# A change to a kernel

A Trainium2 kernel in Tile. Each change is traced through the code before it is run; then its result is given, and at the end why.

## The inputs

From the reference program:

~~~python
kernel_name = 'mk_cond_resid_d4_seqx_r4_9d0153'
~~~

The reference program's inputs, by name, type and shape:

~~~text
x: float32 [32, 64, 1024]
itok_B_78_3631: int32 [32]
itok_B_0_15: int32 [32]
itok_B_1_14: int32 [32]
itok_B_2_6: int32 [32]
L0_cond_log_dt: float32 [64]
L0_cond_C: float32 [64, 64, 2]
L0_cond_log_A_real: float32 [64, 64]
L0_cond_A_imag: float32 [64, 64]
L0_cond_D: float32 [64]
L1_cond_weight: float32 [16, 1024, 1024]
L2_cond_weight: float32 [16, 1024, 1024]
L3_cond_W_gate: float32 [2752, 1024]
L3_cond_W_up: float32 [2752, 1024]
L3_cond_W_down: float32 [1024, 2752]
L3_cond_A_gate: float32 [1, 16, 16, 1024]
L3_cond_B_gate: float32 [1, 16, 2752, 16]
L3_cond_A_up: float32 [1, 16, 16, 1024]
L3_cond_B_up: float32 [1, 16, 2752, 16]
L3_cond_A_down: float32 [1, 16, 16, 2752]
L3_cond_B_down: float32 [1, 16, 1024, 16]
~~~

## The kernel

This version passes the check below. Parts that the changes do not touch are left out, as marked.

~~~python
import math
from collections import deque
from contextlib import ExitStack
import concourse.bass as bass
import concourse.tile as tile
from concourse import mybir
from concourse._compat import with_exitstack
F32 = mybir.dt.float32
I32 = mybir.dt.int32
AF = mybir.ActivationFunctionType
ALU = mybir.AluOpType
PE = mybir.EngineType.PE
SP = mybir.EngineType.SP
DVE = mybir.EngineType.DVE
ACT = mybir.EngineType.Activation
POOL = mybir.EngineType.Pool
P = 128
B, H, L = 32, 64, 1024
NS = 64
KT = L // P
NCK = 4
BC = B // NCK
TC = BC * H
F = 2752
FM = F // (2 * P)
FH = FM * P
REST = P // 2
BLOCKS = ((0, 2), (2, 6), (6, FM))
MB = 4
MG = 2
NG = FM // MG
EARLY = 16
FIRST_LOADS = 8
ROTATING = 9
HA = 4
SEG = 2
TH = TC // 2
KH = KT // 2
TQ, KQ = TH // 2, KH // 2
QP = KQ * P
R = 16
S = 32
NE = 16
GROUPS = (4, 4, 8, 8, 8, 8, 8, 8, 8)
HG = max(GROUPS)
LQ = 32
KROW = P + L
TWO_PI = 2.0 * math.pi
MAGIC = 1.5 * 2.0**23
# ... lines 50 to 54 left out
PI_IN = 3.1415925
CO_LVAL = 0
CO_SEL = CO_LVAL + 2 * LQ
CO_HALF = CO_SEL + LQ
CO_SGN = CO_HALF + 1
CO_POS = CO_SGN + 1
CO_R = CO_POS + KT
CO_OFF = CO_R + 1
CO_BM = CO_OFF + FM + 1
CO_N = CO_BM + 2 * H
# ... lines 65 to 90 left out
):
    nc = tc.nc
    cpool = ctx.enter_context(tc.tile_pool(name="cpool", bufs=1))
    xpool = ctx.enter_context(tc.tile_pool(name="xpool", bufs=2))
    wpool = ctx.enter_context(tc.tile_pool(name="wpool", bufs=ROTATING))
    psum = ctx.enter_context(
        tc.tile_pool(name="psum", bufs=8, space=bass.MemoryType.PSUM)
    )
    dpool = ctx.enter_context(
        tc.tile_pool(name="dpool", bufs=1, space=bass.MemoryType.DRAM)
    )
    def ps_tile(name):
        return psum.tile([P, 512], F32, tag="ps", name=name)
    cst = cpool.tile([P, CO_N], F32, tag="cst", name="cst")
    bmask = cst[:, CO_BM : CO_BM + 2 * H]
    def x_tile(c):
        return xpool.tile([P, KT, TC], F32, tag="x", name=f"x{c}")
    ctx.enter_context(tc.manual_schedule(engines={PE}))
    place = x_tile("_early")
    xs = [x_tile(0)]
    first = ExitStack()
    epool = first.enter_context(tc.tile_pool(name="epool", bufs=1, side="right"))
    early = [epool.tile([P, L], F32, tag=f"e{i}", name=f"early{i}") for i in range(EARLY)]
    early += [
        place[:, i : i + L // TC].rearrange("p k t -> p (k t)")
        for i in range(0, KT, L // TC)
    ]
    cd = dpool.tile([NCK - 1, P, H // HA, HA * KT * BC], F32, tag="cd", name="cd")
    ids_sb = cpool.tile([1, 3 * B], I32, tag="ids", name="ids_sb")
    nc.sync.dma_start(ids_sb, ids)
    loads = []
    def layers(c):
        for b in range(c * BC, (c + 1) * BC + 1):
            if b < (c + 1) * BC:
                yield 0, b
            if b > c * BC:
                yield 1, b - 1
    def adapter_id(layer, b, last):
        with ExitStack() as after:
            if len(last) > 3:
                after.enter_context(tc.issue_after(last[-4]))
            return nc.values_load(
                ids_sb[0:1, layer * B + b : layer * B + b + 1],
                engines=[SP],
                min_val=0,
                max_val=NE - 1,
            )
    def load_weight(e, layer, b, kt, own):
        name = f"wa{layer}_{b}_{kt}"
        wt = early.pop(0) if own else wpool.tile([P, L], F32, tag="w", name=name)
        w = (w1, w2)[layer]
        load = nc.sync.dma_start(wt, w[bass.ds(e, 1), kt].rearrange("e p f -> p (e f)"))
        return wt, load.ins
    own = {3 * i + 2 for i in range(len(early))}
    held = {}
    def first_weights():
        rotating = [k for k in range(3 * len(early)) if k not in own][:ROTATING]
        last, at_ = [], None
        for k in sorted([*own, *rotating]):
            layer, b = list(layers(0))[k // KT]
            if at_ != k // KT:
                at_, e = k // KT, adapter_id(layer, b, last)
                last.append(None)
            held[k], last[-1] = load_weight(e, layer, b, k % KT, k in own)
            yield
    def weights():
        k = 0
        for layer, b in (at_ for c in range(NCK) for at_ in layers(c)):
            e = None
            for kt in range(KT):
                if k in held:
                    yield held.pop(k)
                else:
                    if e is None:
                        e = adapter_id(layer, b, loads)
                        loads.append(None)
                    wt, loads[-1] = load_weight(e, layer, b, kt, False)
                    yield wt
                k += 1
    stream = weights()
    before = first_weights()
    def fetch(ha):
        for _ in range(FIRST_LOADS if ha == 0 else 1):
            next(before, None)
    convolution(tc, cst, consts, xt, xf, ssm, lens, xs[0], cd, ps_tile, fetch)
    for _ in before:
        pass
    came = {}
    later = deque()
    def fill(us):
        while later and later[0][0] <= us:
            cost, f = later.popleft()
            us -= cost
            f()
    def flush():
        while later:
            later.popleft()[1]()
    def bring(c, quarters):
        if quarters[0] == 0:
            xs.append(x_tile(c))
            with tc.issue_after(done_first[0]):
                nc.sync.dma_start(xs[c], xt[:, c])
        n = H // HA // 4
        for q in quarters:
            t = wpool.tile([P, n * HA, KT * BC], F32, tag="w", name=f"cv{c}_{q}")
            with tc.issue_after(done_first[0]):
                nc.sync.dma_start(
                    t.rearrange("p i k -> p (i k)"),
                    cd[c - 1, :, q * n : (q + 1) * n].rearrange("p g e -> p (g e)"),
                )
            came[q] = t
    def take(c, quarters):
        n, half = H // 4, KT * BC // 2
        for q in quarters:
            t = came.pop(q)
            for i in (0, 1):
                def add(q=q, t=t, i=i):
                    rows_ = slice(i * half, (i + 1) * half)
                    xv = xs[c].rearrange("p k (b h) -> p (k b) h", h=H)
                    xv = xv[:, rows_, q * n : (q + 1) * n]
                    nc.vector.tensor_add(xv, xv, t.rearrange("p i k -> p k i")[:, rows_])
                later.append((1.0, add))
    il = cpool.tile([P, 3 * NCK], I32, tag="il", name="il")
    nc.sync.dma_start(il, ids_lora)
    rowf = cpool.tile([P, 3 * NCK], F32, tag="rowf", name="rowf")
    nc.vector.tensor_scalar(
        rowf, il, float(R), cst[:, CO_R : CO_R + 1], ALU.mult, ALU.add
    )
    rows_half = cpool.tile([P, NCK, 2], I32, tag="rowh", name="rows_half")
    nc.vector.tensor_copy(rows_half.rearrange("p c t -> p (c t)"), rowf[:, NCK:])
    rows = cpool.tile([P, NCK, FM + 1], I32, tag="rows", name="rows")
    for c in range(NCK):
        nc.vector.tensor_scalar(
            rows[:, c, :],
            cst[:, CO_OFF : CO_OFF + FM + 1],
            rowf[:, c : c + 1],
            None,
            ALU.add,
        )
    ypool = ctx.enter_context(tc.tile_pool(name="ypool", bufs=1, reuse_waits="tile"))
    def adapter(layer, b):
        c, lo = b // BC, (b % BC) * H
        acc = ps_tile(f"pa{layer}_{b}")
        for kt in range(KT):
            wt = next(stream)
            for s in range(2):
                for i in range(4):
                    nc.tensor.matmul(
                        acc[i * S : (i + 1) * S, s * 256 : (s + 1) * 256],
                        xs[c][:, kt, lo + s * S : lo + (s + 1) * S],
                        wt[:, i * 256 : (i + 1) * 256],
                        start=(kt == 0 and s == 0),
                        stop=(kt == KT - 1),
                        skip_group_check=True,
                    )
        y = ypool.tile([P, 512], F32, tag="y", name=f"y{layer}_{b}")
        nc.vector.transpose(y, acc)
        cols = xs[c][:, :, lo : lo + H].rearrange("p k (s t) -> p k s t", t=S)
        nc.vector.tensor_add(cols, cols, y.rearrange("p (s k t) -> p k s t", s=2, t=S))
    def adapters(c):
        for layer, b in layers(c):
            yield adapter(layer, b)
    for _ in adapters(0):
        pass
    done_first = [loads[-1]]
    first.close()
    ctx.enter_context(tc.manual_schedule(engines={DVE, ACT}))
    hpool = ctx.enter_context(tc.tile_pool(name="hpool", bufs=1, reuse_waits="tile"))
    gpool = ctx.enter_context(tc.tile_pool(name="gpool", bufs=2, reuse_waits="tile"))
    def gather(t, table, at_):
        nc.gpsimd.indirect_dma_start(
            out=t,
            out_offset=None,
            in_=table,
            in_offset=bass.IndirectOffsetOnAxis(ap=at_, axis=0),
        )
    def b_rows(c, piece):
        t = gpool.tile([P, 4, P], F32, tag="bgu", name=f"bgu_{c}_{piece}")
        gather(t.rearrange("p g f -> p (g f)"), bgu, rows[:, c, piece : piece + 1])
        return t
    apool = ctx.enter_context(
        tc.tile_pool(name="apool", bufs=MB // MG, side="right", reuse_waits="tile")
# ... lines 273 to 275 left out
    qpool = [phase.enter_context(
        tc.tile_pool(name="qpool", bufs=1, side="right", reuse_waits="tile")
    )]
    sums = [dpool.tile([7, P, 4 * QP], F32, tag=f"sums{i}", name=f"sums{i}") for i in range(2 * NG)]
    parts = [dpool.tile([4, P, 3 * QP], F32, tag=f"parts{i}", name=f"parts{i}") for i in range(2 * NG)]
    cols = []
    def columns(table, c, n, name):
        raw = gpool.tile([P, BC, n, R], F32, tag="raw", name=f"raw_{name}", bufs=1)
        for b in range(BC):
            with ExitStack() as after:
                if len(cols) > 3:
                    after.enter_context(tc.issue_after(cols[-4]))
                e = nc.values_load(
                    ids_sb[0:1, 2 * B + c * BC + b : 2 * B + c * BC + b + 1],
                    engines=[POOL],
                    min_val=0,
                    max_val=NE - 1,
                )
            load = nc.gpsimd.dma_start(
                raw[:, b], table[bass.ds(e, 1)].rearrange("e p n r -> (e p) n r")
            )
            cols.append(load.ins)
        def in_order():
            t = gpool.tile([P, n, BC, R], F32, tag="at", name=f"at_{name}", bufs=1)
            nc.scalar.copy(t, raw.rearrange("p b n r -> p n b r"))
            return t.rearrange("p n b r -> p n (b r)")
        return in_order
    FIRST, SECOND = slice(0, P // 2), slice(P // 2, P)
    tms = {}
    for name in "gu":
        tms[name] = hpool.tile([P, 2 * H], F32, tag=f"tm_{name}", name=f"tm_{name}")
    rest1 = hpool.tile([P, TC], F32, tag="rest1", name="rest1")
    rest2 = hpool.tile([P, 2, TH], F32, tag="rest2", name="rest2")
    def pair(j):
        return slice(2 * R * j, 2 * R * (j + 1))
# ... lines 311 to 323 left out
    def low_rank_down(at, acts, name, tv, last):
        v = gpool.tile([P, 2 * H], F32, tag="tv", name=f"tv_{name}", bufs=2)
        ps = low_rank(at, len(acts), lambda i: acts[i], name)
        nc.vector.tensor_mul(v, ps, bmask)
        if tv is not None:
            nc.vector.tensor_add(v, v, tv)
        if last:
            for j in range(BC // 2):
                t = rest2[pair(j % 2), j // 2, 2 * H * (j % 2) :][:, : 2 * H]
                nc.vector.tensor_copy(t, v[pair(j)])
        return v
    def expand(bt, name, groups):
# ... lines 336 to 347 left out
        lt = gpool.tile([P, 4, TC], F32, tag="lt", name=f"lt_{name}", bufs=1)
        def take_over():
            for j, ps in enumerate(banks):
                nc.scalar.copy(
                    lt[:, :n, 2 * H * j : 2 * H * (j + 1)],
                    ps[:, : n * 2 * H].rearrange("p (i t) -> p i t", i=n),
                )
        return lt, take_over
    def sides(a11, a12, a21, a22, s1, s2, s3, s4):
        nc.vector.tensor_add(s1, a21, a22)
        nc.vector.tensor_sub(s2, s1, a11)
        nc.vector.tensor_sub(s3, a11, a21)
        nc.vector.tensor_sub(s4, a12, s2)
        return a11, a12, s4, a22, s1, s2, s3
    def stationary(w, n, s):
        a11, a12, a21, a22 = (w[i][:, k, :n, :] for i in (0, 1) for k in (0, 1))
        s1, s2, s4 = (s[:, i, :n, :] for i in range(3))
        return sides(a11, a12, a21, a22, s1, s2, a21, s4)
    def moving(b11, b12, b21, b22, t1, t2, t3, t4):
        nc.vector.tensor_sub(t1, b12, b11)
        nc.vector.tensor_sub(t2, b22, t1)
        nc.vector.tensor_sub(t3, b22, b12)
        nc.vector.tensor_sub(t4, b21, t2)
        return b11, b21, b22, t4, t1, t2, t3
    def low_rank_of(c, gi, g):
        name = f"{c}_{gi}_{g}"
        lt, copy = expand(b_rows(c, 2 * gi + g), name, [("gu"[g], i) for i in range(4)])
        return lt.rearrange("p (i m) t -> p i m t", i=2), copy
    def halves_sides(gi, g, m):
        name = f"{gi}_{g}_{m}"
        wt = []
        for i in (0, 1):
            t = wpool.tile([P, 2, KH, P], F32, tag="w", name=f"wf{i}_{name}")
            nc.sync.dma_start(
                t.rearrange("p k s f -> p (k s f)"), (wg, wu)[g][i, MG * gi + m]
            )
            wt.append(t)
        st = qpool[0].tile([P, 3, KH, P], F32, tag=f"s{m}", name=f"s_{name}")
        return wt, st, stationary(wt, KH, st)
    def halves(c, gi, g, o, xb, sides0, behind, also=lambda: None):
        name = f"{c}_{gi}_{g}"
        lt, copy_lt = low_rank_of(c, gi, g)
        wts, sts, sides_of = ([x] for x in sides0)
        def kept(q):
            src = [
                [wts[m][0] for m in range(MG)],
                [wts[m][1] for m in range(MG)],
                [sts[m][:, 0:2] for m in range(MG)],
                [sts[m][:, 2:3] for m in range(MG)],
            ][q]
            n = 1 if q == 3 else 2
            t = qpool[0].tile([P, 2, 4, KQ, P], F32, tag="kept", name=f"kept{q}_{name}", bufs=2)
            a11, a12, a21, a22 = (
                src[m][:, :, k * KQ : (k + 1) * KQ, :] for m in range(MG) for k in range(2)
            )
            sides(a11, a12, a21, a22, *(t[:, :n, i] for i in range(4)))
            nc.gpsimd.dma_start(
                sums[2 * gi + g][2 * q : 2 * q + n].rearrange("j p e -> p j e"),
                t[:, :n].rearrange("p j i k f -> p j (i k f)"),
            )
        def kept_parts():
            d = parts[2 * gi + g]
            for lo, n, at_ in ((0, 1, [wts[m][1][:, 0:1] for m in range(MG)]), (1, 3, sts)):
                to = d[lo : lo + n].rearrange("j p e -> p j e")
                nc.gpsimd.dma_start(
                    to[:, :, : 2 * QP], at_[0][:, :n].rearrange("p j k f -> p j (k f)")
                )
                nc.gpsimd.dma_start(
                    to[:, :, 2 * QP :],
                    at_[1][:, :n, KQ:].rearrange("p j k f -> p j (k f)"),
                )
        for m in range(MG):
            ws = sides_of[m]
            def product(ps, j, start):
                for kt in range(KH):
                    nc.tensor.matmul(
                        ps,
                        ws[j][:, kt, :],
                        xb[j][:, kt, :],
                        start=start and kt == 0,
                        stop=kt == KH - 1,
                        skip_group_check=True,
                    )
            pa, pb, pc = (ps_tile(f"pf{i}_{name}_{m}")[:, :TH] for i in range(3))
            c11, c12, c21, c22 = (
                o[:, i, m, t * TH : (t + 1) * TH] for i in (0, 1) for t in (0, 1)
            )
            u, v = (
                gpool.tile([P, 2 * TQ], F32, tag=f"u{i}", name=f"u{i}_{name}_{m}", bufs=1)
                for i in range(2)
            )
            product(pa, 0, True)
            nc.scalar.copy(u, pa)
            product(pb, 5, True)
            nc.scalar.copy(v, pb)
            nc.vector.tensor_add(u, v, u)
            if m == 0:
                copy_lt()
                for at_, x in zip((wts, sts, sides_of), halves_sides(gi, g, 1)):
                    at_.append(x)
                kept_parts()
                also()
            else:
                fill(1.3)
            product(pc, 6, True)
            nc.vector.tensor_add(c22, pc, u)
            if m == 1:
                fill(1.3)
            product(pb, 4, True)
            nc.vector.tensor_add(c22, pb, c22)
            kept(2 * m)
            product(pa, 1, False)
            nc.scalar.copy(c11, pa)
            product(pb, 2, False)
            nc.vector.tensor_add(c12, pb, u)
            kept(2 * m + 1)
            product(pc, 3, False)
            nc.vector.tensor_add(c21, pc, u)
            o_m = o[:, :, m]
            nc.vector.tensor_add(o_m, o_m, lt[:, :, m])
        return behind()
    def quarters(c, gi, g, o, xb, _, behind, also=lambda: None):
        name = f"{c}_{gi}_{g}"
        lt, copy_lt = low_rank_of(c, gi, g)
        at_sums = {0: 0, 1: 1, 6: 2, 3: 3, 4: 4, 5: 5, 2: 6}
        at_parts = {6: 0, 4: 1, 5: 2, 2: 3}
        raw = {0: 0, 1: 1, 3: 2}
        def load(js):
            bs, as_ = [], []
            for j in js:
                t = wpool.tile([P, 3, KQ, P], F32, tag="w", name=f"wb{j}_{name}")
                src = wq[2 * gi + g, raw[j]] if j in raw else parts[2 * gi + g][at_parts[j]]
                nc.sync.dma_start(t.rearrange("p i k f -> p (i k f)"), src)
                bs.append(t)
            for j in js:
                t = wpool.tile([P, 4, KQ, P], F32, tag="w", name=f"wa{j}_{name}")
                nc.sync.dma_start(
                    t.rearrange("p i k f -> p (i k f)"), sums[2 * gi + g][at_sums[j]]
                )
                as_.append(t)
            return [
                [b[:, 0], b[:, 1], a[:, 3], b[:, 2], a[:, 0], a[:, 1], a[:, 2]]
                for a, b in zip(as_, bs)
            ]
        def unit(js, start, mid, copies=None):
            n = len(js)
            ws = load(js)
            def product(ps, i, start):
                for w, j, to in zip(ws, js, range(n)):
                    for k in range(KQ):
                        nc.tensor.matmul(
                            ps[:, to * TQ : (to + 1) * TQ],
                            w[i][:, k, :],
                            xb[:, j, SLOT[i], k, :],
                            start=start and k == 0 and to == 0,
                            stop=k == KQ - 1,
                            skip_group_check=True,
                        )
            js_ = "".join(map(str, js))
            banks = [ps_tile(f"pq{i}_{name}_{js_}")[:, : n * TQ] for i in range(4)]
            pa, pb, pc, pd = banks
            t = gpool.tile([P, 4, 2 * TQ], F32, tag="t", name=f"t_{name}_{js_}", bufs=1)
            c11, c12, c21, c22 = (t[:, i, : n * TQ] for i in range(4))
            u, v = (
                gpool.tile([P, 2 * TQ], F32, tag=f"u{i}", name=f"u{i}_{name}_{js_}", bufs=1)[
                    :, : n * TQ
                ]
                for i in range(2)
            )
            fill(start)
            product(pa, 0, True)
            nc.scalar.copy(u, pa)
            product(pb, 5, True)
            nc.scalar.copy(v, pb)
            if copies:
                copies()
            nc.vector.tensor_add(u, v, u)
            product(pc, 6, True)
            nc.vector.tensor_add(c22, pc, u)
            product(pd, 4, True)
            nc.vector.tensor_add(c22, pd, c22)
            if callable(mid):
                mid()
            else:
                fill(mid)
            product(pa, 1, False)
            nc.scalar.copy(c11, pa)
            product(pc, 3, False)
            nc.vector.tensor_add(c21, pc, u)
            product(pd, 2, False)
            nc.vector.tensor_add(c12, pd, u)
            return [
                t[:, :, i * TQ : (i + 1) * TQ].rearrange("p (m q) n -> p m q n", m=2)
                for i in range(n)
            ]
        def quarter(t):
            return [
                t[:, i, :, q * TH : (q + 1) * TH].rearrange("p m (q n) -> p m q n", q=2)
                for i in (0, 1)
                for q in (0, 1)
            ]
        add = nc.vector.tensor_add
        c11, c12, c21, c22 = quarter(o)
        l11, l12, _, _ = quarter(lt)
        (p1,) = unit((0,), 0.9, 0.0, copy_lt)
        nc.scalar.copy(c12, p1)
        also()
        add(c11, p1, l11)
        p6, p7 = unit((5, 6), 1.3, 1.3)
        add(c12, c12, p6)
        add(c21, c12, p7)
        def l12_():
            add(c12, c12, l12)
            fill(0.6)
        p5, p4 = unit((4, 3), 0.5, l12_)
        add(c22, c21, p5)
        add(c21, c21, p4)
        add(c12, c12, p5)
        p2, p3 = unit((1, 2), 0.0, lambda: add(o[:, 1], o[:, 1], lt[:, 1]))
        add(c11, c11, p2)
        add(c12, c12, p3)
        return behind()
    def gated(c, gi, xb, sides0, between, behind):
        f = quarters if c else halves
        act = apool.tile([P, 2, MG, TC], F32, tag="act", name=f"act_{c}_{gi}")
        sides0 = f(c, gi, 0, act, xb, sides0, lambda: c or halves_sides(gi, 1, 0))
        between(2 * gi)
        def silu():
            for i in (0, 1):
                nc.scalar.activation(act[:, i], act[:, i], AF.Silu)
        up = gpool.tile([P, 2, MG, TC], F32, tag="cu", name=f"up_{c}_{gi}", bufs=1)
        sides0 = f(c, gi, 1, up, xb, sides0, behind, silu)
        act_d = apool.tile([P, MG, 4, TH], F32, tag="actd", name=f"actd_{c}_{gi}")
        ab = []
        def times_up(i):
            nc.vector.tensor_mul(act[:, i], act[:, i], up[:, i])
        def moving_act(m):
            a = act[:, :, m]
            q = [a[:, h, t * TH : (t + 1) * TH] for h in (0, 1) for t in (0, 1)]
            ab.append(moving(*q, *(act_d[:, m, j] for j in range(4))))
        for i in (0, 1):
            later.append((1.2, lambda i=i: times_up(i)))
        for m in range(MG):
            later.append((1.7, lambda m=m: moving_act(m)))
        return act, ab, sides0
    def rest(c):
        bt = b_rows(c, 2 * NG)
        wts, pss = [], []
        def load():
            i = len(wts)
            wt = wpool.tile([P, KT, P], F32, tag="w", name=f"wr{i}_{c}")
            nc.sync.dma_start(wt.rearrange("p k f -> p (k f)"), wr[i])
            wts.append(wt)
        def products():
            i = len(pss)
            ps = ps_tile(f"pr{i}_{c}")
            for kt in range(KT):
                nc.tensor.matmul(
                    ps,
                    wts[i][:, kt, :],
                    xs[c][:, kt, :],
                    start=(kt == 0),
                    stop=(kt == KT - 1),
                )
            pss.append(ps)
        load()
        if c == 0:
            products()
            nc.scalar.copy(rest1, pss[0])
            yield
        load()
        yield
        if c:
            products()
            nc.scalar.copy(rest1, pss[0])
        yield
        products()
        lt, copy = expand(bt, f"{c}_rest", (("g", 0), ("u", 1), ("u", 2), ("g", 2)))
        copy()
        nc.vector.tensor_add(lt[:, 0], lt[:, 0], rest1)
        nc.vector.tensor_add(lt[:, 1], pss[1], lt[:, 1])
        nc.scalar.activation(rest1, lt[:, 0], AF.Silu)
        nc.vector.tensor_mul(rest1, rest1, lt[:, 1])
        load()
        products()
        v, up = lt[:, 2], lt[:, 3]
        nc.vector.tensor_add(v, pss[2], v)
        nc.scalar.copy(up[SECOND], v[FIRST])
        a = rest2.rearrange("p i t -> p (i t)")
        nc.gpsimd.memset(a[FIRST], 0.0)
        nc.scalar.activation(a[SECOND], v[SECOND], AF.Silu)
        nc.vector.tensor_mul(a[SECOND], a[SECOND], up[SECOND])
        yield
    SLOT = (0, 2, 3, 6, 4, 5, 1)
    def prepare(c, name, at):
        x_c = xs[c]
        ps = low_rank(at, KT, lambda i: x_c[:, i, :], f"{name}_{c}")
        nc.vector.tensor_mul(tms[name], ps, bmask)
    def moving_of(c):
        x_c = xs[c]
        xq = [
            x_c[:, k * KH : (k + 1) * KH, t * TH : (t + 1) * TH]
            for k in (0, 1)
            for t in (0, 1)
        ]
        if c == 0:
            xd = qpool[0].tile([P, 7, KH, TH], F32, tag="xd", name=f"xd_{c}")
            for i, q in enumerate((0, 2, 3)):
                nc.scalar.copy(xd[:, 4 + i], xq[q])
            xb = moving(*xq, *(xd[:, i] for i in range(4)))
            return (xd[:, 4], xd[:, 5], xd[:, 6], *xb[3:])
        xd = qpool[0].tile([P, 7, 7, KQ, TQ], F32, tag="xd", name=f"xd_{c}")
        def q_of(k, t):
            q = xq[2 * k + t].rearrange("p (k s) (t n) -> p k t s n", k=2, t=2)
            return [q[:, i] for i in (0, 1)]
        def at_(j):
            return [xd[:, j, 2 * i : 2 * i + 2] for i in (0, 1)]
        def halves_of(i):
            b11, b12, b21, b22 = (q_of(k, t)[i] for k in (0, 1) for t in (0, 1))
            moving(b11, b12, b21, b22, *(at_(j)[i] for j in (4, 5, 6, 3)))
            for j, q in zip(range(3), (b11, b21, b22)):
                nc.scalar.copy(at_(j)[i], q)
        b11, b12, b21, b22, t1, t2, t4 = (xd[:, :, i] for i in range(7))
        return (
            xd,
            lambda: halves_of(0),
            lambda: halves_of(1),
            lambda: (
                nc.vector.tensor_sub(t1, b12, b11),
                nc.vector.tensor_sub(t2, b22, t1),
                nc.vector.tensor_sub(b12, b22, b12),
            ),
            lambda: nc.vector.tensor_sub(t4, b21, t2),
        )
    kept_back = []
    def store():
        while kept_back:
            c, h = kept_back.pop()
            for ht in (h, h + KH):
                nc.scalar.dma_start(out[c, ht], xs[c][:, ht, :])
    def ffn(c, xb, sides0, others):
        x_c = xs[c]
        more_come = c + 1 < NCK
        def other(us=0.0):
            if more_come:
                fill(us)
                next(others, None)
        def between(i):
            if i > 2:
                if i == 3:
                    flush()
                other(5.0)
            elif more_come and i < 2:
                store()
                bring(c + 1, (2 * i, 2 * i + 1))
                take(c + 1, (2 * i, 2 * i + 1))
        left = rest(c)
        if c == 0:
            next(left)
        tv = None
        for block, (m0, m1) in enumerate(BLOCKS):
            last = m1 == FM
            n = 2 * (m1 - m0) + (0 if block else 2)
            at = columns(ad[:, block, :, :n], c, n, f"d{block}_{c}")
            todo = deque((h, s0) for h in range(KH) for s0 in range(m0, m1, SEG))
            down = {}
            def down_sides():
                nonlocal sides0
                if not todo:
                    if c == 0 and not last and sides0 is None:
                        sides0 = halves_sides(m1 // MG, 0, 0)
                    return
                h, s0 = todo.popleft()
                name = f"{c}_{block}_{h}_{s0}"
                wt = wpool.tile([P, 2, 2, SEG, P], F32, tag="w", name=f"wd_{name}")
                nc.sync.dma_start(
                    wt.rearrange("p i k s f -> p (i k s f)"), wd[h, s0 // SEG]
                )
                st = gpool.tile([P, 3, SEG, P], F32, tag="s", name=f"s_{name}")
                down[h, s0] = stationary([wt[:, 0], wt[:, 1]], SEG, st)
            acts, ab = [], []
            groups = range(m0 // MG, m1 // MG)
            for gi in groups:
                end = gi == groups[-1]
                def behind():
                    if end:
                        down_sides()
                    elif c == 0:
                        return halves_sides(gi + 1, 0, 0)
                act, ab_, sides0 = gated(c, gi, xb, sides0, between, behind)
                acts.append(act)
                ab.append(ab_)
                if end:
                    flush()
                    if block:
                        other()
                else:
                    between(2 * gi + 1)
            if block == 0:
                next(left)
                between(1)
                next(left)
                flush()
            for _ in left:
                pass
            at = at()
            down_sides()
            if block == 0:
                wl = gpool.tile([P, KH, 3, P], F32, tag="cu", name=f"wm_{c}", bufs=1)
                nc.sync.dma_start(wl[:, :, :2], wd_tile)
                nc.vector.tensor_sub(wl[:, :, 2], wl[:, :, 0], wl[:, :, 1])
            if c == 0 and last:
                phase.close()
                qpool[0] = ctx.enter_context(
                    tc.tile_pool(name="qpool1", bufs=1, side="right", reuse_waits="tile")
                )
            ab = [x for ab_ in ab for x in ab_]
            tiles = [act[:, :, m] for act in acts for m in range(MG)]
            ins = [act[:, i, :] for i in (0, 1) for act in tiles]
            if last:
                wl = gpool.tile([P, 2, 2, L // 2], F32, tag="lt", name=f"wl_{c}", bufs=1)
                for t in (0, 1):
                    wl_t = wl[:, t].rearrange("p i f -> p (i f)")
                    gather(wl_t[FIRST], bd, rows_half[FIRST, c, t : t + 1])
                    with tc.issue_after(done_first[0]):
                        nc.sync.dma_start(wl_t[SECOND], wd_rest)
                if more_come:
                    table = columns(ag, c + 1, KT, f"g_{c + 1}")
            elif block == 0:
                ins += [rest1, rest2.rearrange("p i t -> p (i t)")]
            for h in range(KH):
                name = f"{c}_{block}_{h}"
                if last and h > 1 and more_come:
                    prepare(c + 1, "gu"[h - 2], ready)
                banks = [ps_tile(f"po{j}_{name}") for j in range(4)]
                home = {0: 0, 5: 1, 6: 2, 4: 3, 1: 4, 3: 5, 2: 6}
                pss = [banks[home[j] // 2][:, home[j] % 2 * TH :][:, :TH] for j in range(7)]
                for s0 in range(m0, m1, SEG):
                    end = s0 + SEG == m1
                    ws = down.pop((h, s0))
                    tails = {}
                    if block == 0:
                        w = [wl[:, h, i] for i in range(3)]
                        tails = {1: (w[0], 0), 3: (w[1], 0), 4: (w[1], 1), 2: (w[2], 1)}
                    elif end and last:
                        if h == 0:
                            nc.vector.tensor_sub(wl[:, 1, 0], wl[:, 1, 0], wl[:, 1, 1])
                        w = [[wl[:, t, i, h * P : (h + 1) * P] for i in (0, 1)] for t in (0, 1)]
                        tails = {1: (w[0][0], 0), 3: (w[0][1], 0), 4: (w[1][1], 1), 2: (w[1][0], 1)}
                    for j in (0, 5, 6, 4, 1, 3, 2):
                        terms = [(ws[j][:, i, :], ab[s0 - m0 + i][j]) for i in range(SEG)]
                        if j in tails:
                            w, t = tails[j]
                            a = rest2[:, t] if last else rest1[:, t * TH : (t + 1) * TH]
                            terms.insert(SEG if s0 == m0 else 0, (w, a))
                        for i, term in enumerate(terms):
                            nc.tensor.matmul(
                                pss[j],
                                *term,
                                start=(s0 == m0 and i == 0 and home[j] % 2 == 0),
                                stop=(end and i == len(terms) - 1),
                                skip_group_check=True,
                            )
                    down_sides()
                    if s0 == m0 and (block == 1 or (last and h == 0)):
                        other()
                    if h == 0 and s0 == m0:
                        tv = low_rank_down(at, ins, f"d{block}_{c}", tv, last)
                    if s0 == m0 and last and h and more_come:
                        if h < KH - 1:
                            ready = table()
# ... lines 819 to 821 left out
                u = gpool.tile([P, 3, TH], F32, tag="t", name=f"uo_{name}", bufs=1)
                p1, p2, p3, p4, p5, p6, p7 = pss
                x11, x12, x21, x22 = (
                    x_c[:, h + i * KH, t * TH : (t + 1) * TH] for i in (0, 1) for t in (0, 1)
                )
                u1, u2, u3 = (u[:, i] for i in range(3))
                add = nc.vector.tensor_add
                nc.scalar.copy(u1, p1)
                store()
                add(x11, p2, x11)
                add(u2, p6, u1)
                add(u3, p7, u2)
                add(x22, p5, x22)
                add(x12, p5, x12)
                add(x21, p4, x21)
                add(x12, p3, x12)
                if last and h == KH - 1 and more_come:
                    steps[KH]()
                add(x22, x22, u3)
# ... lines 841 to 843 left out
                if last:
                    kept_back.append((c, h))
                if (block == 1 and h < KH - 1) or (last and h == 0):
                    other()
                if last and h == 0 and more_come:
                    steps = moving_of(c + 1)
        if not more_come:
            store()
        return steps[0] if more_come else None
    for name in "gu":
        prepare(0, name, columns(ag if name == "g" else au, 0, KT, f"{name}_0")())
    sides0 = halves_sides(0, 0, 0)
    xb = moving_of(0)
    for c in range(NCK):
        xb = ffn(c, xb, sides0, adapters(c + 1) if c + 1 < NCK else iter(()))
        sides0 = None
def convolution(tc, cst, consts, xt, xf, ssm, lens, x0, cd, ps_tile, fetch):
    nc = tc.nc
    with ExitStack() as ctx:
        s1 = ctx.enter_context(tc.tile_pool(name="s1", bufs=1))
        s2 = ctx.enter_context(tc.tile_pool(name="s2", bufs=2))
        s3 = ctx.enter_context(tc.tile_pool(name="s3", bufs=3))
        dram = ctx.enter_context(
            tc.tile_pool(name="kdram", bufs=1, space=bass.MemoryType.DRAM)
        )
        par = s1.tile([P, 6, H], F32, tag="par", name="par")
        nc.sync.dma_start(par, ssm)
        nc.sync.dma_start(cst, consts)
        ln = s1.tile([P, B], I32, tag="len", name="ln")
        nc.sync.dma_start(ln, lens.partition_broadcast(P))
        nc.sync.dma_start(x0, xt[:, 0])
        aim, cre, cim, dskip = (par[:, i, :] for i in range(2, 6))
        n_small = [0]
        def small():
            n_small[0] += 1
            return s1.tile([P, H], F32, tag=f"sm{n_small[0]}", name=f"sm{n_small[0]}")
        def col(i):
            return cst[:, i : i + 1]
        def tt(o, a, b, op):
            nc.vector.tensor_tensor(o, a, b, op)
            return o
        def reduced(theta, k):
            nc.vector.tensor_scalar(k, theta, 1.0 / TWO_PI, MAGIC, ALU.mult, ALU.add)
            nc.vector.tensor_scalar(k, k, MAGIC, None, ALU.subtract)
            for part in (C1, C2, C3):
                nc.vector.scalar_tensor_tensor(theta, k, -part, theta, ALU.mult, ALU.add)
            nc.vector.tensor_scalar(theta, theta, PI_IN, -PI_IN, ALU.min, ALU.max)
            return theta
        def cosine(o, r, k):
            nc.scalar.activation(k, r, AF.Abs)
            nc.scalar.activation(o, k, AF.Sin, scale=-1.0, bias=col(CO_HALF))
        def exponential(v):
            n = v.shape[1]
            def new(name, dtype=F32):
                return s1.tile([P, n], dtype, tag=f"ex{name}", name=f"ex{name}")
# ... lines 899 to 915 left out
        def big(g, tag, pool, pairs):
            n = GROUPS[g]
            t = pool.tile([P, (1 + pairs) * HG * LQ], F32, tag=f"b{tag}", name=f"b{tag}{g}")
            if pairs:
                return t[:, : 2 * n * LQ].rearrange("p (i h l) -> p i h l", i=2, h=n)
            return t[:, : n * LQ].rearrange("p (h l) -> p h l", h=n)
        def over_l(g, ap):
            h0, n = sum(GROUPS[:g]), GROUPS[g]
            return ap[:, h0 : h0 + n].unsqueeze(2).to_broadcast([P, n, LQ])
        def powers(g, v, pool, tag):
            o = big(g, tag, pool, True)
            for i in range(2):
                at_ = cst[:, CO_LVAL + i * LQ : CO_LVAL + (i + 1) * LQ]
                at_ = at_.unsqueeze(1).to_broadcast([P, GROUPS[g], LQ])
                nc.gpsimd.tensor_tensor(o[:, i], over_l(g, v), at_, ALU.mult)
            return o
        sized, made = [], []
        def sizes(g):
            rho = powers(g, x, s2, "rho")
            done = nc.scalar.activation(rho, rho, AF.Exp)
            sized.append(done.ins)
            return rho
# ... lines 938 to 986 left out
        kps = dram.tile([H, KROW], F32, tag="kp", name="kp")
        zero = s1.tile([H, P], F32, tag="zero", name="zero")
        nc.gpsimd.memset(zero, 0.0)
        nc.gpsimd.dma_start(kps[:, :P], zero)
        def kernels(g):
# ... lines 992 to 1025 left out
            ks = s2.tile([LQ, HG, LQ], F32, tag="ks", name=f"ks{g}")
# ... lines 1027 to 1032 left out
        def convolve(kp, row, ha, between):
            uf = s3.tile([P, HA, KT, B], F32, tag="uf", name=f"uf{ha}", bufs=2)
            nc.sync.dma_start(uf, xf[:, ha : ha + HA])
            fetch(ha)
            tmp = s2.tile([P, HA, KT * B], F32, tag="tmp", name=f"tmp{ha}")
            for i in range(0, HA, 2):
                hk = s3.tile([P, 2, L], F32, tag="hk", name=f"hk{ha + i}")
# ... lines 1040 to 1070 left out
            co = s1.tile([P, NCK - 1, HA * KT, BC], F32, tag="co", name=f"co{ha}")
# ... lines 1072 to 1078 left out
        lnf = s1.tile([P, B], F32, tag="lnf", name="lnf")
        mask = s1.tile([P, KT, B], F32, tag="mask", name="mask")
# ... lines 1081 to 1091 left out
            def more():
                if len(ready) < min(g + 3, len(GROUPS)):
                    ready.append(kernels(len(ready)))
# ... lines 1095 to 1110 left out
def _layouts(np, v):
    cont = np.ascontiguousarray
    x = v["x"]
    xt = x.reshape(NCK, TC, KT, P).transpose(3, 0, 2, 1)
    xf = x.reshape(B, H, KT, P)[..., ::-1].transpose(3, 1, 2, 0)
    def states(a):
        return np.concatenate([a.T, a.T])
# ... lines 1118 to 1129 left out
    def adapters(w):
        w = w.reshape(NE, KT, 4, S, KT, P)
        return w.transpose(0, 4, 5, 2, 1, 3).reshape(NE, KT, P, L)
    def halves(w, axis):
        w = np.moveaxis(w, axis, 0)
        return w[: 2 * FH].reshape(2, FM, P, -1), w[2 * FH :]
    def hidden(w):
        w, left = halves(w, 0)
        w = w.reshape(2, FM, P, KT, P).transpose(0, 1, 4, 3, 2).reshape(2, FM, P, L)
        left = left.reshape(-1, KT, P).transpose(2, 1, 0)
        return w, left[:, :, :P], left[:, :, P:]
    wg, wg1, wg2 = hidden(v["L3_cond_W_gate"])
    wu, wu1, wu2 = hidden(v["L3_cond_W_up"])
    wr = np.stack([wg1, wu1, np.concatenate([wu2, wg2], axis=2)])
    def quarters(w):
        w = w.reshape(2, NG, MG, P, 2, 2, QP)
        w = np.stack([w[0, :, :, :, 0], w[0, :, :, :, 1], w[1, :, :, :, 1]], axis=1)
        return np.concatenate([w[:, :, 0, :, 0], w[:, :, 0, :, 1], w[:, :, 1, :, 1]], axis=3)
# ... lines 1148 to 1152 left out
    def a_columns(a):
        return a[0].reshape(NE, R, KT, P).transpose(0, 3, 2, 1)
# ... lines 1155 to 1165 left out
    def b_rows(b):
        b, left = halves(b[0].transpose(1, 0, 2).reshape(F, NE * R), 0)
        b = b.reshape(2, NG, MG, P, NE * R).transpose(1, 4, 0, 2, 3)
        return b.reshape(NG, NE * R, 2 * MG, P), left.T
    (bg, bg_left), (bu, bu_left) = b_rows(v["L3_cond_B_gate"]), b_rows(v["L3_cond_B_up"])
    bgu = np.zeros((FM + 1, NE * R, 4, P), np.float32)
# ... lines 1172 to 1204 left out
def kernel(**inputs):
# ... lines 1206 to 1210 left out
    args = [
        nc.dram_tensor(
# ... lines 1213 to 1216 left out
    out = nc.dram_tensor("out_y", (NCK, KT, P, TC), F32, kind="ExternalOutput").ap()
# ... lines 1218 to 1226 left out
~~~

## The check

Each version is built for the chip and then run in the instruction-level simulator with its race detector on. The run must end, and the outputs must be finite and agree with the reference within bounds. A version can fail by a data race, a semaphore race, a deadlock, NaN or inf, wrong values, a read of memory that it has not written, or a refusal by the build. The simulator fills memory that was never written with NaN and refuses most reads of bytes that still belong to an earlier tile. Tile gives a tile its slot at its first write; tiles of one tag take their slots in the order in which the code first writes them, while other ready work may be reordered; a deadlock over slots is found when the kernel is built.

## Change 1, to the kernel above

~~~diff
--- before.py
+++ after.py
@@ -185,13 +185,12 @@
     def flush():
         while later:
             later.popleft()[1]()
-    def bring(c, quarters):
-        if quarters[0] == 0:
-            xs.append(x_tile(c))
-            with tc.issue_after(done_first[0]):
-                nc.sync.dma_start(xs[c], xt[:, c])
+    def bring(c):
+        xs.append(x_tile(c))
+        with tc.issue_after(done_first[0]):
+            nc.sync.dma_start(xs[c], xt[:, c])
         n = H // HA // 4
-        for q in quarters:
+        for q in range(4):
             t = wpool.tile([P, n * HA, KT * BC], F32, tag="w", name=f"cv{c}_{q}")
             with tc.issue_after(done_first[0]):
                 nc.sync.dma_start(
@@ -199,9 +198,9 @@
                     cd[c - 1, :, q * n : (q + 1) * n].rearrange("p g e -> p (g e)"),
                 )
             came[q] = t
-    def take(c, quarters):
+    def take(c):
         n, half = H // 4, KT * BC // 2
-        for q in quarters:
+        for q in range(4):
             t = came.pop(q)
             for i in (0, 1):
                 def add(q=q, t=t, i=i):
@@ -448,25 +447,26 @@
                 kept_parts()
                 also()
             else:
-                fill(1.3)
+                kept(2)
             product(pc, 6, True)
             nc.vector.tensor_add(c22, pc, u)
-            if m == 1:
-                fill(1.3)
             product(pb, 4, True)
             nc.vector.tensor_add(c22, pb, c22)
-            kept(2 * m)
+            kept(3 * m)
             product(pa, 1, False)
             nc.scalar.copy(c11, pa)
             product(pb, 2, False)
             nc.vector.tensor_add(c12, pb, u)
-            kept(2 * m + 1)
+            if m == 0:
+                kept(1)
+            else:
+                fill(2.6)
             product(pc, 3, False)
             nc.vector.tensor_add(c21, pc, u)
             o_m = o[:, :, m]
             nc.vector.tensor_add(o_m, o_m, lt[:, :, m])
         return behind()
-    def quarters(c, gi, g, o, xb, _, behind, also=lambda: None):
+    def quarters(c, gi, g, o, xb, _, early, also=lambda: None):
         name = f"{c}_{gi}_{g}"
         lt, copy_lt = low_rank_of(c, gi, g)
         at_sums = {0: 0, 1: 1, 6: 2, 3: 3, 4: 4, 5: 5, 2: 6}
@@ -489,7 +489,7 @@
                 [b[:, 0], b[:, 1], a[:, 3], b[:, 2], a[:, 0], a[:, 1], a[:, 2]]
                 for a, b in zip(as_, bs)
             ]
-        def unit(js, start, mid, copies=None):
+        def unit(js, mid, copies=None):
             n = len(js)
             ws = load(js)
             def product(ps, i, start):
@@ -514,7 +514,8 @@
                 ]
                 for i in range(2)
             )
-            fill(start)
+            if copies:
+                fill(2.5)
             product(pa, 0, True)
             nc.scalar.copy(u, pa)
             product(pb, 5, True)
@@ -523,17 +524,14 @@
                 copies()
             nc.vector.tensor_add(u, v, u)
             product(pc, 6, True)
-            nc.vector.tensor_add(c22, pc, u)
+            nc.vector.tensor_add(c21, pc, u)
             product(pd, 4, True)
-            nc.vector.tensor_add(c22, pd, c22)
-            if callable(mid):
-                mid()
-            else:
-                fill(mid)
+            nc.vector.tensor_add(c22, pd, c21)
+            mid()
             product(pa, 1, False)
             nc.scalar.copy(c11, pa)
-            product(pc, 3, False)
-            nc.vector.tensor_add(c21, pc, u)
+            product(pb, 3, True)
+            nc.vector.tensor_add(c21, pb, c21)
             product(pd, 2, False)
             nc.vector.tensor_add(c12, pd, u)
             return [
@@ -549,28 +547,29 @@
         add = nc.vector.tensor_add
         c11, c12, c21, c22 = quarter(o)
         l11, l12, _, _ = quarter(lt)
-        (p1,) = unit((0,), 0.9, 0.0, copy_lt)
-        nc.scalar.copy(c12, p1)
+        p1, p6 = unit((0, 5), lambda: fill(1.3), copy_lt)
         also()
         add(c11, p1, l11)
-        p6, p7 = unit((5, 6), 1.3, 1.3)
-        add(c12, c12, p6)
+        add(c12, p1, p6)
+        p7, p5 = unit((6, 4), early)
         add(c21, c12, p7)
-        def l12_():
+        add(c22, c21, p5)
+        add(c12, c12, p5)
+        def rows1():
             add(c12, c12, l12)
-            fill(0.6)
-        p5, p4 = unit((4, 3), 0.5, l12_)
-        add(c22, c21, p5)
-        add(c21, c21, p4)
-        add(c12, c12, p5)
-        p2, p3 = unit((1, 2), 0.0, lambda: add(o[:, 1], o[:, 1], lt[:, 1]))
+            add(o[:, 1], o[:, 1], lt[:, 1])
+        p2, p4 = unit((1, 3), rows1)
         add(c11, c11, p2)
+        (p3,) = unit((2,), lambda: add(c21, c21, p4))
         add(c12, c12, p3)
-        return behind()
     def gated(c, gi, xb, sides0, between, behind):
         f = quarters if c else halves
+        if c:
+            first = lambda: fill(1.3)
+        else:
+            first = lambda: halves_sides(gi, 1, 0)
         act = apool.tile([P, 2, MG, TC], F32, tag="act", name=f"act_{c}_{gi}")
-        sides0 = f(c, gi, 0, act, xb, sides0, lambda: c or halves_sides(gi, 1, 0))
+        sides0 = f(c, gi, 0, act, xb, sides0, first)
         between(2 * gi)
         def silu():
             for i in (0, 1):
@@ -583,12 +582,16 @@
             nc.vector.tensor_mul(act[:, i], act[:, i], up[:, i])
         def moving_act(m):
             a = act[:, :, m]
-            q = [a[:, h, t * TH : (t + 1) * TH] for h in (0, 1) for t in (0, 1)]
-            ab.append(moving(*q, *(act_d[:, m, j] for j in range(4))))
+            b11, b12, b21, b22 = (a[:, h, t * TH : (t + 1) * TH] for h in (0, 1) for t in (0, 1))
+            t1, t2, t3, t4 = (act_d[:, m, j] for j in range(4))
+            ab.append((b11, b21, b22, t4, t1, t2, t3))
+            sub = nc.vector.tensor_sub
+            later.append((0.85, lambda: (sub(t1, b12, b11), sub(t2, b22, t1))))
+            later.append((0.85, lambda: (sub(t3, b22, b12), sub(t4, b21, t2))))
         for i in (0, 1):
             later.append((1.2, lambda i=i: times_up(i)))
         for m in range(MG):
-            later.append((1.7, lambda m=m: moving_act(m)))
+            moving_act(m)
         return act, ab, sides0
     def rest(c):
         bt = b_rows(c, 2 * NG)
@@ -671,9 +674,8 @@
         return (
             xd,
             lambda: halves_of(0),
-            lambda: halves_of(1),
+            lambda: (halves_of(1), nc.vector.tensor_sub(t1, b12, b11)),
             lambda: (
-                nc.vector.tensor_sub(t1, b12, b11),
                 nc.vector.tensor_sub(t2, b22, t1),
                 nc.vector.tensor_sub(b12, b22, b12),
             ),
@@ -693,14 +695,10 @@
                 fill(us)
                 next(others, None)
         def between(i):
-            if i > 2:
-                if i == 3:
-                    flush()
+            if i:
                 other(5.0)
-            elif more_come and i < 2:
+            else:
                 store()
-                bring(c + 1, (2 * i, 2 * i + 1))
-                take(c + 1, (2 * i, 2 * i + 1))
         left = rest(c)
         if c == 0:
             next(left)
@@ -734,18 +732,22 @@
                         down_sides()
                     elif c == 0:
                         return halves_sides(gi + 1, 0, 0)
+                    else:
+                        fill(1.3)
                 act, ab_, sides0 = gated(c, gi, xb, sides0, between, behind)
                 acts.append(act)
                 ab.append(ab_)
                 if end:
                     flush()
-                    if block:
+                    if block == 1:
                         other()
                 else:
                     between(2 * gi + 1)
             if block == 0:
                 next(left)
-                between(1)
+                if more_come:
+                    bring(c + 1)
+                    take(c + 1)
                 next(left)
                 flush()
             for _ in left:
@@ -769,8 +771,8 @@
                 for t in (0, 1):
                     wl_t = wl[:, t].rearrange("p i f -> p (i f)")
                     gather(wl_t[FIRST], bd, rows_half[FIRST, c, t : t + 1])
-                    with tc.issue_after(done_first[0]):
-                        nc.sync.dma_start(wl_t[SECOND], wd_rest)
+                with tc.issue_after(done_first[0]):
+                    nc.sync.dma_start(wl[SECOND, 0].rearrange("p i f -> p (i f)"), wd_rest)
                 if more_come:
                     table = columns(ag, c + 1, KT, f"g_{c + 1}")
             elif block == 0:
@@ -791,6 +793,7 @@
                         tails = {1: (w[0], 0), 3: (w[1], 0), 4: (w[1], 1), 2: (w[2], 1)}
                     elif end and last:
                         if h == 0:
+                            nc.scalar.copy(wl[SECOND, 1], wl[SECOND, 0])
                             nc.vector.tensor_sub(wl[:, 1, 0], wl[:, 1, 0], wl[:, 1, 1])
                         w = [[wl[:, t, i, h * P : (h + 1) * P] for i in (0, 1)] for t in (0, 1)]
                         tails = {1: (w[0][0], 0), 3: (w[0][1], 0), 4: (w[1][1], 1), 2: (w[1][0], 1)}
~~~

### Trace

1. The diff, hunk by hunk.
 - `bring`/`take`: no `quarters`; four `cv` tiles of tag `w` and all eight adds come at once.
 - `halves`: `kept(2)` and the fills move; indices become `kept(3 * m)` and `kept(1)`.
 - `quarters` signature: `behind` becomes `early`, and its return goes.
 - `unit`: the `start` parameter goes; `fill(2.5)` comes only with `copies`; c21 inside t is written first; product 3 goes to bank pb with start True; `mid()` is always called.
 - Combination: units become (0,5), (6,4), (1,3), (2,); `mid` callbacks touch o, lt and p4.
 - `gated`: `first`; `moving_act` is split into two closures per m.
 - `moving_of`: the t1 subtraction moves to step 2.
 - `between`: `bring` is removed, `other` from i=1 on.
 - `ffn`: fill in `behind`, `if block == 1`, `bring` and `take` in block 0.
 - `wl`: one load of `wd_rest`, then a ScalarE copy of the second half.

2. `bring` and `take`. With block 0 = (0, 2) there is one group, gi=0. `gated` calls `between(0)`, which runs `store()`; `end` is true, so `flush()` runs. Then `next(left)`, `bring(c + 1)`, `take(c + 1)`, `next(left)`, `flush()`. x_{c+1} needs the x_{c-1} slot of xpool (bufs=2). Its last readers are the stores from `kept_back`, emptied in `between(0)` by `store()`, which comes before. Does wpool (9 slots) suffice? Held at that point for c=1: one wd tile from `down_sides` and two wr tiles, plus four cv tiles, 7 of 9. The cv readers run in the second `flush()`, before further w tiles beyond those are needed. This closes.

3. Is the count of adapters still right before `moving_of(c + 1)`? `layers` yields 16 for BC=8. Before: `between` i = 3, 4, 6, 7, 8 gives 5; the group ends of blocks 1 and 2 give 2; block 1's h=0..3 gives 4, last h=0 gives 1; block 1 h<3 gives 3, last h=0 gives 1. Sum 16. After: i = 2, 3, 4, 6, 7, 8 gives 6; the ends give 1; the rest 9. Sum 16. xs[c+1] exists before `between(2)`, as `bring` ran in block 0, and the conv adds were flushed. The count holds.

4. `kept` in `halves`. m=0: `kept(3 * 0)` = 0 and `kept(1)`. m=1: `kept(2)`, `kept(3)`. `kept(2)` reads `sts[m][:, 0:2]` for both m; `sts[1]` is appended during m=0 by `halves_sides(gi, g, 1)`. All four q are made once, so `sums` is fully written.

5. `unit` algebra. Before: c22 = pc6 + u + pd4; c21 = pc6 + p3 + u. Now `tensor_add(c21, pc, u)`, `tensor_add(c22, pd, c21)`, then `product(pb, 3, True)` and `tensor_add(c21, pb, c21)`. The sum is the same. Does the start flag in pb hurt the second half of the bank? Start is set only at k=0, to=0. It clears the bank's bits, and to=1 then finds clear bits and overwrites its own columns, which is how the Trainium skill's PSUM page describes groups on disjoint columns. The old product 5 in pb was already read by `nc.scalar.copy(v, pb)`. Tile orders that read before the matmul.

6. Combination values. p1 goes to c11, c12 = p1 + p6, c21 = c12 + p7, c22 = c21 + p5, c12 += p5, then l12 and l's second row. `rows1` adds `lt[:, 1]` to `o[:, 1]`, so c21 and c22 get lt once. c11 += p2, c21 += p4, c12 += p3. The values match the former ones, if the operands still stand when read.

7. Do they still stand? Each unit's results live in `t = gpool.tile([P, 4, 2 * TQ], F32, tag="t", ..., bufs=1)`, and the return value is views of it.
 - (0,5): p1 is read by `add(c11, p1, l11)`, both by `add(c12, p1, p6)`, before the next unit. Closed.
 - (6,4): p7 and p5 are read by three adds before the third unit. `early` runs inside the unit and reads none of t. Closed.
 - (1,3): p2 is read by `add(c11, c11, p2)` before the fourth unit. p4 is read only in `(p3,) = unit((2,), lambda: add(c21, c21, p4))`.

8. The fourth unit by hand, c=1, gi=0, g=0, js=(2,). It creates a new tile of tag `t`, the only slot being held by the (1,3) tile. On VectorE the order written is: `tensor_add(u, v, u)`, `tensor_add(c21, pc, u)` with c21 = `t[:, 2, :TQ]` of the new tile, `tensor_add(c22, pd, c21)`, then `mid()`, that is `add(c21, c21, p4)`, reading `t[:, :, TQ:2*TQ]` of the old tile. The new tile takes its slot at its first write, `tensor_add(c21, pc, u)`. That write waits for the release of the old tile. The release depends on all its accessors, among them the add of p4. That add stands two VectorE instructions behind the waiting write.

9. Could the scheduler bring the p4 add forward? `ctx.enter_context(tc.manual_schedule(engines={DVE, ACT}))` is entered before gpool is made, so VectorE keeps the written order. Even without that, the add reads only outer c21 and p4, but here the order is fixed. Does `bufs=2` of gpool help? No: the tile call itself gives `bufs=1` for the tag. Does `reuse_waits="tile"` loosen the release? No: the old tile as a whole has a pending reader, in columns the old tile used. The cycle stands: write waits for release, release for read, read for the write ahead of it.

10. Remaining places. `moving_act` binds its four a-views and t-views per call, and `times_up` is queued before the subtractions, so order in `later` is right. `ab` is filled at once with views; matmuls come after `flush()`. `moving_of`: step 1 is `halves_of(0)`, step 2 `halves_of(1)` then t1 from b12 and b11, both complete; `tensor_sub(b12, b22, b12)` is still later. The tuple still has five entries, so `steps[KH]` is index 4.

11. `wl`: `gather` fills FIRST of both t; the load fills `wl[SECOND, 0]`; `nc.scalar.copy(wl[SECOND, 1], wl[SECOND, 0])` comes before the subtraction in the h=0 block and before any matmul on wl. Partitions 64 to 127 both sides, legal on ScalarE. `down_sides` passed as `early` adds one w tile beside the four of (1,3) and earlier ones, at most 9 live, and its readers come in the h loop. No fault there.

12. Weighing. The only fault found is the p4 read after the first write of the successor in a one-slot tag. It is met in the first `quarters` call, on every schedule, because VectorE order is manual. A stale read would need Tile to release the old tile before its last reader, which its rule excludes. The forecast is a slot deadlock, found at build.

Verdict before the run: it deadlocks (chance of passing: 4 in 100).

### Result

The version deadlocked.

~~~text
DeadlockException: Deadlock detected!
Tile x2_8334 (needed by I-8335, InstDMACopy from kernel.py::191) is waiting for a slot of tag 'x' of pool 'xpool' (bufs=2); all of that tag's slots are held by x0_73, x1_3627.
Tile raw_d1_1_8609 (needed by I-8620, InstDMACopy from kernel.py::293) is waiting for a slot of tag 'raw' of pool 'gpool' (bufs=1); all of that tag's slots are held by raw_d0_1_7763.
Tile bgu_1_2_8699 (needed by I-8702, InstDMACopy from kernel.py::260) is waiting for a slot of tag 'bgu' of pool 'gpool' (bufs=2); all of that tag's slots are held by bgu_1_10_8326, bgu_1_1_8081.
Tile t_1_0_0_2_8051 (needed by I-8063, InstTensorTensor from kernel.py::527) is waiting for a slot of tag 't' of pool 'gpool' (bufs=1); all of that tag's slots are held by t_1_0_0_13_8001.
Tile wd_1_0_0_0_8201 (needed by I-8202, InstDMACopy from kernel.py::721) is waiting for a slot of tag 'w' of pool 'wpool' (bufs=9); all of that tag's slots are held by wa0_1_0_1_8110, wa2_1_0_0_8045, wa4_1_0_1_8171, wa5_1_0_1_8112, wa6_1_0_1_8169, wb0_1_0_1_8106, wb4_1_0_1_8167, wb5_1_0_1_8108, wb6_1_0_1_8165.
If the tiles on a line above must be live at the same time, raise bufs= for their tag or give some of them another tag.
  line 1221, in kernel: with tile.TileContext(nc) as tc:
~~~

## Trying a fix

Step 8 found this. The line for t_1_0_0_2_8051 (I-8063, kernel.py::527, bufs=1) is its waiting write, and the holder t_1_0_0_13_8001 is its (1,3) tile, which holds p4. The repair tried here reads p4 before `unit((2,), ...)` writes; c21 is ready by then.

~~~diff
--- before.py
+++ after.py
@@ -561,5 +561,6 @@
         p2, p4 = unit((1, 3), rows1)
         add(c11, c11, p2)
-        (p3,) = unit((2,), lambda: add(c21, c21, p4))
+        add(c21, c21, p4)
+        (p3,) = unit((2,), lambda: None)
         add(c12, c12, p3)
     def gated(c, gi, xb, sides0, between, behind):
~~~

Every view of the (1,3) tile is now read before the fourth unit's first write, so the single slot of tag t can pass on. The add has the same operands: c21 already holds p7 and its low-rank term. The waits on x, raw, bgu and w should clear as its consequences. No tile is added. The remaining risk is a later fault in chunks 1 to 3, such as the slots of w or the left-out lines that call the steps. Chance of passing: 87 in 100.

The patched version passed the check.

The pass confirms that moving the p4 read ahead of the fourth unit cures the deadlock for the check (the patched version was not run on a chip). It gives up only the place of that one add inside the unit, between products 4 and 1; the other hunks of the change stay, though no run tested any of them alone. The risk named for later chunks and the left-out lines did not show. No other printed callback reads a unit's result.

## Why change 1 failed

The deciding rule is that a tile takes its slot at its first write and the slot is freed only after all accessors of the old tile; the check states the first half and the trace the second. Before the change, each `unit` result was read before the next call. The callbacks `l12_` and the add of `lt[:, 1]` touched `o` and `lt`, and the `fill(0.6)` in `l12_` ran queued work that reads no tile of tag `t`. So no reader of an old tile of that tag stood behind the first write of the next one.

On a chip. The build stops while the instructions are being ordered, so no program exists and nothing reaches a chip.

The trace in hindsight. Step 8 decided it and step 9 closed it with the manual VectorE order. One clause of step 11 is inexact: `down_sides` also reads its w tile on VectorE, through `stationary`, and only the matmul readers come in the h loop; the forecast does not rest on it. Recounted: 16 adapter steps per chunk both before (5 + 2 + 9) and after (6 + 1 + 9), three adds that read p7 and p5, and two VectorE instructions from the blocked write to the p4 add. The patched version passes with the rest of the change in place, so it settles the doubts of steps 2, 3, 5 and 11 for the check: the single `bring`, the moved `other` calls, product 3 in `pb`, and the `wl` copy. Step 10 takes the order in which the entries of `steps` are called, and of those calls only `steps[KH]()` is printed; the rest likely stands in left-out lines, and the pass agrees with that order.

To carry over. When a callback or any later line reads an earlier tile of a tag, find the new tile that needs its slot; with one slot it is the next tile of the tag. Every access of the old tile must be able to finish before the first write of the new one. An access deadlocks if it stands behind that write on a manually ordered engine, or if it waits for that write through other instructions.
